# A change to a kernel

A Trainium2 kernel in Tile. Each change is traced through the code before it is run; then its result is given, and at the end why.

## The inputs

From the reference program:

~~~python
kernel_name = 'mk_hybrid_d1_jaxref_r8_591ad9'
~~~

The reference program's inputs, by name, type and shape:

~~~text
L0_attn_a_hidden_states: float32 [8, 512, 128]
L0_attn_a_ln_weight: float32 [128]
L0_attn_a_ln_bias: float32 [128]
L0_attn_a_k_weight: float32 [512, 128]
L0_attn_a_q_weight: float32 [512, 128]
L0_attn_a_bias: float32 [128]
L0_attn_b_w_qkv: float32 [384, 128]
L0_attn_b_w_out: float32 [128, 128]
L0_ffn_gate_w: float32 [128, 8]
L0_ffn_gate_b: float32 [8]
L0_ffn_w1: float32 [8, 128, 512]
L0_ffn_b1: float32 [8, 512]
L0_ffn_w2: float32 [8, 512, 128]
L0_ffn_b2: float32 [8, 128]
L0_ffn_ws1: float32 [128, 512]
L0_ffn_bs1: float32 [512]
L0_ffn_ws2: float32 [512, 128]
L0_ffn_bs2: float32 [128]
~~~

## The kernel

This version passes the check below. Parts that the changes do not touch are left out, as marked.

~~~python
import math
from contextlib import ExitStack
import concourse.bass as bass
import concourse.tile as tile
from concourse import mybir
from concourse.masks import make_identity
from concourse._compat import with_exitstack
F32 = mybir.dt.float32
F32R = mybir.dt.float32r
BF16 = mybir.dt.bfloat16
I32 = mybir.dt.int32
AF = mybir.ActivationFunctionType
ALU = mybir.AluOpType
AX = mybir.AxisListType
PSUM = bass.MemoryType.PSUM
SP = mybir.EngineType.SP
PE = mybir.EngineType.PE
ACT = mybir.EngineType.Activation
DVE = mybir.EngineType.DVE
POOL = mybir.EngineType.Pool
P = 128
NB = 8
T = 4
S = P * T
NT = NB * T
TOK = NB * S
I = 512
IC = I // P
E = 8
HID = 512
HC = HID // P
NH = 16
HD = P // NH
RT = 256
NTILE = 2 * TOK // RT + E - 1
REG = TOK + RT
ROWS = E * REG + (E - 1) * RT
CX = P + 2
# ... lines 39 to 42 left out
B_1 = B_2 + P
NW = B_1 + HC
S_MAX = 1.0 - 1e-06
LN_EPS = 1e-05
LN2_EPS = 1e-12
THREE = ((0, 0), (0, 1), (1, 0))
@with_exitstack
def model_kernel(
    ctx: ExitStack,
    tc: tile.TileContext,
    hidden: bass.AP,
    ln_w: bass.AP,
    ln_b: bass.AP,
    k_w: bass.AP,
    q_w: bass.AP,
    a_bias: bass.AP,
    w_qkv: bass.AP,
    w_out: bass.AP,
    gate_w: bass.AP,
    gate_b: bass.AP,
    w1: bass.AP,
    b1: bass.AP,
    w2: bass.AP,
    b2: bass.AP,
    ws1: bass.AP,
    bs1: bass.AP,
    ws2: bass.AP,
    bs2: bass.AP,
    out: bass.AP,
):
    nc = tc.nc
    const = ctx.enter_context(tc.tile_pool(name="const", bufs=1))
    work = ctx.enter_context(tc.tile_pool(name="work", bufs=2))
    small = ctx.enter_context(tc.tile_pool(name="small", bufs=3))
    ps_mm = ctx.enter_context(tc.tile_pool(name="ps_mm", bufs=3, space=PSUM))
    ps_y = ctx.enter_context(tc.tile_pool(name="ps_y", bufs=2, space=PSUM))
    ps_tr = ctx.enter_context(tc.tile_pool(name="ps_tr", bufs=2, space=PSUM))
# ... lines 80 to 86 stand in the diff
    kw = fixed([P, IC, P], "kw")
    nc.sync.dma_start(out=kw, in_=k_w.rearrange("(p c) d -> p c d", c=IC))
    load_x(1)
    lnw_bc = fixed([P, P], "lnw_bc")
    nc.sync.dma_start(out=lnw_bc, in_=ln_w.partition_broadcast(P))
    lnb_bc = fixed([P, P], "lnb_bc")
    nc.sync.dma_start(out=lnb_bc, in_=ln_b.partition_broadcast(P))
    bias_bc = fixed([P, P], "bias_bc")
    nc.sync.dma_start(out=bias_bc, in_=a_bias.partition_broadcast(P))
    qw = fixed([P, IC, P], "qw")
    nc.sync.dma_start(out=qw, in_=q_w.rearrange("(p c) d -> p c d", c=IC))
    for b in range(2, NB):
        load_x(b)
    gw_sb = fixed([P, E], "gw_sb")
    nc.sync.dma_start(out=gw_sb, in_=gate_w)
    gb_bc = fixed([P, E], "gb_bc")
    nc.sync.dma_start(out=gb_bc, in_=gate_b.partition_broadcast(P))
    b1_rows = fixed([(E + 1) * HC, P], "b1_rows")
    nc.sync.dma_start(out=b1_rows[: E * HC], in_=b1.rearrange("e (c p) -> (e c) p", p=P))
    nc.sync.dma_start(out=b1_rows[E * HC :], in_=bs1.rearrange("(c p) -> c p", p=P))
    ws1_sb = work.tile([P, HID], F32, tag="xn", name="ws1_sb")
    nc.sync.dma_start(out=ws1_sb, in_=ws1)
    ws2_sb = fixed([P, HC, P], "ws2_sb")
    nc.sync.dma_start(out=ws2_sb, in_=ws2.rearrange("(c p) d -> p c d", p=P))
    wr = fixed([P, E, NW], "wr")
    nc.sync.dma_start(out=wr[:, :, :W_2], in_=w1.rearrange("e d f -> d e f"))
    for e in range(E):
        nc.sync.dma_start(
            out=wr[:, e, W_2:B_2].rearrange("p (c d) -> p c d", c=HC),
            in_=w2[e].rearrange("(c p) d -> p c d", p=P),
        )
        nc.sync.dma_start(out=wr[:, e, B_2:B_1], in_=b2[e].partition_broadcast(P))
    bs2_bc = fixed([P, P], "bs2_bc")
    nc.sync.dma_start(out=bs2_bc, in_=bs2.partition_broadcast(P))
    wqkv_rows = fixed([P, 3, P], "wqkv_rows")
    nc.sync.dma_start(out=wqkv_rows, in_=w_qkv.rearrange("(j p) d -> p j d", p=P))
    wout_rows = fixed([P, P], "wout_rows")
    nc.sync.dma_start(out=wout_rows, in_=w_out)
    ident = fixed([P, P], "ident")
    make_identity(nc, ident)
    def constant(value, name, n=1):
        t = fixed([P, n], name)
# ... lines 129 to 135 stand in the diff
        for base, channel, pattern in (first, last):
            nc.gpsimd.affine_select(
                out=t, in_=t, compare_op=ALU.is_ge, fill=0.0, base=base,
                pattern=pattern, channel_multiplier=channel,
            )
    def numbers(shape, pattern, name, base=0, channel=0):
        t = fixed(shape, name)
        nc.gpsimd.iota(
            t, pattern=pattern, base=base, channel_multiplier=channel,
            allow_small_or_imprecise_dtypes=True,
        )
        return t
    before = fixed([P, P], "before", BF16)
    nc.gpsimd.memset(before, 1.0)
    nc.gpsimd.affine_select(
        out=before, in_=before, compare_op=ALU.is_ge, fill=0.0, base=-1,
        pattern=[[1, P]], channel_multiplier=-1,
    )
    ones = fixed([P, P], "ones", BF16)
    nc.gpsimd.memset(ones, 1.0)
    rank = numbers([P, E], [[-1, E]], "rank", base=E)
    expert = numbers([P, E], [[1, E]], "expert")
    region = numbers([P, E], [[REG, E]], "region")
    limits = numbers([P, TOK // RT], [[RT, TOK // RT]], "limits")
    tiles = numbers([P, NTILE], [[1, NTILE]], "tiles")
    tile_row = numbers([P, NTILE], [[RT, NTILE]], "tile_row")
    token2 = numbers([P, NB, T], [[2 * S, NB], [2, T]], "token2", channel=2 * T)
    upto = fixed([P, E, E], "upto")
    nc.gpsimd.memset(upto, 1.0)
    nc.gpsimd.affine_select(
        out=upto, in_=upto, compare_op=ALU.is_ge, fill=0.0, base=0,
        pattern=[[1, E], [-1, E]], channel_multiplier=0,
    )
    mask = fixed([P, NH, HD], "mask")
    nc.gpsimd.memset(mask, 1.0)
    within(mask, (0, 1, [[-HD, NH], [0, HD]]), (HD - 1, -1, [[HD, NH], [0, HD]]))
    own = fixed([P, E], "own")
    nc.gpsimd.memset(own, 1.0)
    within(own, (0, 1, [[-P // E, E]]), (P // E - 1, -1, [[P // E, E]]))
    row0 = numbers([P, 1], [[0, 1]], "row0", channel=PR)
    shift = fixed([P, E], "shift")
    nc.vector.tensor_scalar(shift, expert, float(REG - RT), None, op0=ALU.mult)
    nc.vector.tensor_mul(shift, shift, own)
    pad0 = fixed([P, 1], "pad0")
    nc.vector.tensor_reduce(pad0, shift, AX.X, ALU.add)
    nc.vector.tensor_add(pad0, pad0, row0)
    pad = fixed([P, PR, CX], "pad")
    nc.gpsimd.memset(pad, 0.0)
    to2 = numbers([P, PR], [[2, PR]], "to2", base=2 * (TOK + P * PR), channel=2 * PR)
    nc.vector.tensor_copy(pad[:, :, P], to2)
    xs = [nc.dram_tensor(f"xs{i}", [ROWS, CX], F32).ap() for i in range(2)]
    ys = [nc.dram_tensor(f"ys{i}", [YROWS, P], F32).ap() for i in range(2)]
    for i in range(2):
        nc.sync.dma_start(
            out=xs[i][E * REG :].rearrange("(p r) c -> p r c", r=PR),
            in_=pad[: (E - 1) * RT // PR],
        )
    nc.vector.tensor_scalar_add(pad[:, :, P], to2, float(-2 * P * PR))
    def transposes(sources, name):
        n = sources[0].shape[0]
        pt = ps_tr.tile([P, S], F32, tag="tr", name=f"tr_{name}")
        for j, src in enumerate(sources):
            nc.tensor.transpose(pt[:, j * P : j * P + n], src, ident[:n, :n])
        return pt[:, : (len(sources) - 1) * P + n]
# ... lines 200 to 310 stand in the diff
            for c in range(IC):
                nc.tensor.matmul(
# ... lines 313 to 328 stand in the diff
    gw_hl = fixed([P, 2, E], "gw_hl", F32R)
    ws1_hl = fixed([P, 2, HID], "ws1_hl", F32R)
    def lay_out():
        parts(gw_hl, gw_sb)
        parts(ws1_hl, ws1_sb)
        nc.vector.tensor_copy(b1T, transposes([b1_rows], "b1"))
        nc.vector.tensor_copy(
            wr[:, :, B_1:], b1T[:, : E * HC].rearrange("p (e c) -> p e c", c=HC)
        )
        nc.gpsimd.tensor_add(
            wr[:, :, B_2:B_1], wr[:, :, B_2:B_1], bs2_bc[:, None, :].to_broadcast([P, E, P])
        )
        nc.scalar.copy(
            wqkvT.rearrange("p j d -> p (j d)"),
            transposes([wqkv_rows[:, j] for j in range(3)], "wqkv"),
        )
        nc.vector.tensor_copy(woutT, transposes([wout_rows], "wout"))
    mid = ctx.enter_context(tc.tile_pool(name="mid", bufs=2))
    tops = fixed([P, 2, NT], "tops")
    probs = fixed([P, 2, NT], "probs")
    count = fixed([P, E], "count", BF16)
    x_hl = {}
    def scatter(group, dst, rows, src):
        i = nc.gpsimd.indirect_dma_start(
            out=dst[:], out_offset=bass.IndirectOffsetOnAxis(ap=rows, axis=0),
            in_=src, in_offset=None,
# ... lines 355 to 394 stand in the diff
            )
        first_largest(0)
        nc.vector.scalar_tensor_tensor(
            lg, in0=oh[:, 0], scalar=-3e38, in1=lg, op0=ALU.mult, op1=ALU.add
        )
        first_largest(1)
        both = small.tile(full, BF16, tag="both", name=f"both_{name}")
# ... lines 402 to 410 stand in the diff
        )
# ... lines 412 to 432 stand in the diff
        hT = mid.tile([P, HC, S], F32, tag="hTs", name=f"hTs_{name}")
        for c in range(HC):
            h_ps = ps_mm.tile([P, S], F32, tag="mm", name=f"hs_{name}_{c}")
            for n, (i, j) in enumerate(THREE):
                nc.tensor.matmul(
                    h_ps, lhsT=ws1_hl[:, i, c * P : (c + 1) * P], rhs=hl[:, j],
# ... lines 439 to 445 stand in the diff
                nc.tensor.matmul(
# ... lines 447 to 453 stand in the diff
        c_ps = ps_one.tile([P, E], F32, tag="one", name=f"c_{layer}")
        nc.tensor.matmul(c_ps, lhsT=ones, rhs=count, start=True, stop=True)
        cnt = fresh([P, E], "cnt")
        nc.vector.tensor_copy(cnt, c_ps)
        pads = fresh([P, E], "pads")
        nc.vector.tensor_mul(pads, cnt, own)
        pad1 = fresh([P, 1], "pad1")
        nc.vector.tensor_reduce(pad1, pads, AX.X, ALU.add)
        pad_row = fresh([P, 1], "pad_row", I32)
        nc.vector.tensor_add(pad_row, pad1, pad0)
        scatter(f"to_experts{layer}", xs[layer], pad_row, pad.rearrange("p r c -> p (r c)"))
        M = TOK // RT
        over = fresh([P, E, M], "over")
        nc.vector.tensor_tensor(
            over, cnt[:, :, None].to_broadcast([P, E, M]),
            limits[:, None, :].to_broadcast([P, E, M]), ALU.is_gt,
        )
        nt = fresh([P, E], "nt")
        nc.vector.tensor_reduce(nt, over, AX.X, ALU.add)
        ends = fresh([P, E, E], "ends")
        nc.vector.tensor_mul(ends, upto, nt[:, None, :].to_broadcast([P, E, E]))
        end = fresh([P, E], "end")
        nc.vector.tensor_reduce(end, ends, AX.X, ALU.add)
        full = [P, NTILE, E]
        past = fresh(full, "past")
        nc.vector.tensor_tensor(
            past, tiles[:, :, None].to_broadcast(full), end[:, None, :].to_broadcast(full),
            ALU.is_ge,
        )
        of = fresh([P, NTILE], "of")
        nc.vector.tensor_reduce(of, past, AX.X, ALU.add)
        nc.vector.tensor_mul(past, past, nt[:, None, :].to_broadcast(full))
        begin = fresh([P, NTILE], "begin")
        nc.vector.tensor_reduce(begin, past, AX.X, ALU.add)
        where = fresh([P, 2, NTILE], "where", I32)
        nc.vector.tensor_scalar_min(where[:, 0], of, float(E - 1))
        r = fresh([P, NTILE], "r")
        nc.vector.scalar_tensor_tensor(
            r, in0=of, scalar=float(REG), in1=tile_row, op0=ALU.mult, op1=ALU.add
        )
        nc.vector.scalar_tensor_tensor(
            where[:, 1], in0=begin, scalar=float(-RT), in1=r, op0=ALU.mult, op1=ALU.add
        )
        return of, where
    def routed(layer, of, where, ring):
        def fetch(i):
            why = "computed on the chip, in range for any counts"
            r = nc.values_load(
                where[0:1, 1, i : i + 1], engines=[SP], min_val=0, max_val=ROWS - RT,
                skip_runtime_bounds_check_because=why,
            )
            e = nc.values_load(
                where[0:1, 0, i : i + 1], engines=[SP], min_val=0, max_val=E - 1,
                skip_runtime_bounds_check_because=why,
            )
            xt = ring.tile([P, 2, CX], F32, tag="xt", name=f"xt_{layer}_{i}", bufs=5)
            nc.sync.dma_start(
                out=xt, in_=xs[layer][bass.ds(r, RT)].rearrange("(p j) c -> p j c", j=2)
            )
            ws = ring.tile([P, NW], F32, tag="ws", name=f"ws_{layer}_{i}", bufs=5)
            nc.sync.dma_start(out=ws, in_=wr[:, bass.ds(e, 1)].rearrange("p a n -> p (a n)"))
            return xt, ws
        def output_part(i, j, xt, ws, hT, y_ps, y):
            for c in range(HC):
                nc.tensor.matmul(
                    y_ps[:, j], lhsT=hT[:, c, j * P : (j + 1) * P],
                    rhs=ws[:, W_2 + c * P : W_2 + (c + 1) * P],
                    start=(c == 0), stop=(c == HC - 1),
                )
        def send(i, j, ws, y_ps, y, to):
            nc.vector.tensor_add(y[:, j], y_ps[:, j], ws[:, B_2:B_1])
            scatter(f"to_tokens{layer}", ys[layer], to[:, j : j + 1], y[:, j])
        def hidden_part(i, m, w_hl, hl):
            h_ps = ps_mm.tile([P, 2, RT], F32, tag="mm", name=f"h_{layer}_{i}_{m}")
            for q in range(2):
                c = 2 * m + q
                for n, (a, v) in enumerate(THREE):
                    nc.tensor.matmul(
                        h_ps[:, q], lhsT=w_hl[:, a, c * P : (c + 1) * P], rhs=hl[:, v],
                        start=(n == 0), stop=(n == 2),
                    )
            return h_ps
# ... lines 536 to 542 stand in the diff
        def split(i):
            w_hl[i] = ring.tile([P, 2, HID], F32R, tag="w_hl", name=f"w_hl_{layer}_{i}")
            parts(w_hl[i], fetched[i][1][:, :W_2])
        def turned(i):
            xt = fetched[i][0]
            return transposes([xt[:, j, :P] for j in range(2)], f"t{layer}_{i}")
        def turn(i, pt):
            t_hl[i] = ring.tile([P, 2, RT], F32R, tag="t_hl", name=f"t_hl_{layer}_{i}")
            parts(t_hl[i], pt)
        with tc.manual_schedule(engines={PE, ACT, DVE}):
            turn(0, turned(0))
            split(0)
            for i in range(NTILE + 1):
                p = i - 1
                if i + AHEAD < NTILE:
                    fetched[i + AHEAD] = fetch(i + AHEAD)
                if i < NTILE:
                    hT[i] = ring.tile([P, HC, RT], F32, tag="hT", name=f"hT_{layer}_{i}")
                    h0 = hidden_part(i, 0, w_hl[i], t_hl[i])
                if i + 1 < NTILE:
                    pt = turned(i + 1)
                if p >= 0:
                    xt, ws = fetched[p]
                    y_ps = ps_y.tile([P, 2, P], F32, tag="y", name=f"y_{layer}_{p}")
                    y = ring.tile([P, 2, P], F32, tag="yo", name=f"yo_{layer}_{p}", bufs=3)
                    to = ring.tile([P, 2], I32, tag="to", name=f"to_{layer}_{p}", bufs=3)
                    output_part(p, 0, xt, ws, hT[p], y_ps, y)
                if i < NTILE:
                    h1 = hidden_part(i, 1, w_hl[i], t_hl[i])
                if p >= 0:
                    output_part(p, 1, xt, ws, hT[p], y_ps, y)
                if i < NTILE:
                    gelu(i, 0, h0, fetched[i][1], hT[i])
                if p >= 0:
                    nc.vector.scalar_tensor_tensor(
                        to, in0=xt[:, :, P + 1], scalar=of[:, p : p + 1], in1=xt[:, :, P],
                        op0=ALU.not_equal, op1=ALU.add,
                    )
                if i + 1 < NTILE:
                    turn(i + 1, pt)
                    split(i + 1)
                if p >= 0:
                    send(p, 0, ws, y_ps, y, to)
                if i < NTILE:
                    gelu(i, 1, h1, fetched[i][1], hT[i])
                if p >= 0:
# ... lines 589 to 595 stand in the diff
    def fetch_y(layer, b, pool):
        y = pool.tile([P, T, 2, P], F32, tag="y2", name=f"y2_{layer}_{b}", bufs=3)
        nc.sync.dma_start(
            out=y,
            in_=ys[layer][2 * S * b : 2 * S * (b + 1)].rearrange(
                "(p t k) d -> p t k d", t=T, k=2
            ),
        )
        return y
    def combine(layer, b, y):
        for t in range(T):
            i = b * T + t
            for k in range(2):
                nc.vector.scalar_tensor_tensor(
# ... lines 610 to 632 stand in the diff
        for m in range(T // 2):
            kv_ps = ps_mm.tile([P, 2, 2 * P], F32, tag="mm", name=f"kv_ps_{b}_{m}")
            for r in range(2):
                t = 2 * m + r
                nc.tensor.matmul(
                    kv_ps[:, r], lhsT=xnT[:, t * P : (t + 1) * P],
                    rhs=wqkvT[:, 1:3].rearrange("p j d -> p (j d)"), start=True, stop=True,
# ... lines 640 to 645 stand in the diff
                m_ps, lhsT=kf[:, t], rhs=vv[:, t], start=(t == 0), stop=(t == T - 1)
            )
        kvx = pool.tile([P, P + NH], F32, tag="kvx", name=f"kvx_{b}")
        nc.vector.tensor_mul(kvx[:, :P], m_ps[:, :P], mask2)
# ... lines 650 to 655 stand in the diff
            for r in range(2):
                t = 2 * m + r
                nc.tensor.matmul(
                    n_ps[:, r, : P + NH], lhsT=qf[:, t * P : (t + 1) * P], rhs=kvx,
                    start=True, stop=True,
                )
            den = small.tile([P, 2, NH], F32, tag="den", name=f"den_{b}_{m}")
            nc.vector.tensor_scalar_max(den, n_ps[:, :, P : P + NH], 1e-06)
            nc.vector.reciprocal(den, den)
            for r in range(2):
                nc.vector.tensor_mul(
                    ao[:, 2 * m + r].rearrange("p (h e) -> p h e", e=HD),
# ... lines 668 to 715 stand in the diff
        softmax()
        for b in range(NB):
            combine(1, b, fetch_y(1, b, opool))
            nc.sync.dma_start(out=out[b].rearrange("(p t) d -> p t d", t=T), in_=x[b])
_INS = [
    "L0_attn_a_hidden_states",
    "L0_attn_a_ln_weight",
    "L0_attn_a_ln_bias",
    "L0_attn_a_k_weight",
    "L0_attn_a_q_weight",
    "L0_attn_a_bias",
    "L0_attn_b_w_qkv",
    "L0_attn_b_w_out",
    "L0_ffn_gate_w",
    "L0_ffn_gate_b",
    "L0_ffn_w1",
    "L0_ffn_b1",
    "L0_ffn_w2",
    "L0_ffn_b2",
    "L0_ffn_ws1",
    "L0_ffn_bs1",
    "L0_ffn_ws2",
    "L0_ffn_bs2",
]
_OUTS = [((8, 512, 128), "float32")]
def kernel(**inputs):
    import numpy as _np
    import concourse.bacc as _bacc
    import concourse.tile as _tile
    from concourse import mybir as _mybir
    from concourse.bass_utils import run_bass_kernel_spmd as _run
    nc = _bacc.Bacc("TRN2", target_bir_lowering=False, num_devices=1)
    arrays, args = {}, []
    for name in _INS:
        a = _np.ascontiguousarray(inputs[name])
        arrays[f"in_{name}_dram"] = a
        args.append(
            nc.dram_tensor(
                f"in_{name}_dram", a.shape, _mybir.dt.from_np(a.dtype), kind="ExternalInput"
            ).ap()
        )
    for i, (shape, dtype) in enumerate(_OUTS):
        dt = _mybir.dt.from_np(_np.dtype(dtype))
        args.append(nc.dram_tensor(f"out_{i}_dram", shape, dt, kind="ExternalOutput").ap())
    with _tile.TileContext(nc) as tc:
        model_kernel(tc, *args)
    r = _run(nc, [arrays], core_ids=[0])
    return r.results[0]["out_0_dram"]
~~~

## The check

Each version is built for the chip and then run in the instruction-level simulator with its race detector on. The run must end, and the outputs must be finite and agree with the reference within bounds. A version can fail by a data race, a semaphore race, a deadlock, NaN or inf, wrong values, a read of memory that it has not written, or a refusal by the build. The simulator fills memory that was never written with NaN and refuses most reads of bytes that still belong to an earlier tile. Tile gives a tile its slot at its first write; tiles of one tag take their slots in the order in which the code first writes them, while other ready work may be reordered; a deadlock over slots is found when the kernel is built.

## Change 1, to the kernel above

~~~diff
--- before.py
+++ after.py
@@ -80,7 +80,8 @@
     ps_one = ctx.enter_context(tc.tile_pool(name="ps_one", bufs=1, space=PSUM))
     def fixed(shape, name, dt=F32):
         return const.tile(shape, dt, tag=name, name=name)
-    x = [fixed([P, T, P], f"x{b}") for b in range(NB)]
+    pairs = [fixed([P, 2, T, P], f"x{g}") for g in range(NB // 2)]
+    x = [pairs[b // 2][:, b % 2] for b in range(NB)]
     def load_x(b):
         nc.sync.dma_start(out=x[b], in_=hidden[b].rearrange("(p t) d -> p t d", t=T))
     load_x(0)
@@ -129,7 +130,9 @@
         nc.gpsimd.memset(t, value)
         return t
     one = constant(1.0, "one")
-    half = constant(-0.5, "half", T)
+    half = constant(-0.5, "half", 2 * T)
+    zero = constant(0.0, "zero")
+    scrap = fixed([P, 1], "scrap")
     alpha = (2.0 / math.pi) ** 1.125
     sq_bias = constant(alpha * math.pi / 4.0, "sq_bias")
     def within(t, first, last):
@@ -200,111 +203,119 @@
     def parts(dst, src):
         nc.scalar.copy(dst[:, 0], src)
         nc.vector.tensor_sub(dst[:, 1], src, dst[:, 0].bitcast(F32))
-    def inverse_root(r, src, floor, name):
+    def inverse_root(r, src, floor=None):
         if floor is not None:
             nc.vector.tensor_scalar_max(r, src, floor)
             src = r
         nc.gpsimd.tensor_tensor(r, src, half[:, : r.shape[-1]], op=ALU.pow)
+    def column(what, name, n=T):
+        return small.tile([P, n], F32, tag=f"{what}{n}", name=f"{what}_{name}")
+    def stats(srcs, name):
+        n = len(srcs)
+        st = small.tile([P, n, 6], F32, tag=f"bnst{n}", name=f"st_{name}")
+        mv = small.tile([P, n, 2], F32, tag=f"mv{n}", name=f"mv_{name}")
+        for i, src in enumerate(srcs):
+            nc.vector.bn_stats(st[:, i], src)
+        for i in range(n):
+            nc.vector.bn_aggr(mv[:, i], st[:, i])
+        return mv
+    def inverse_std(mv, name):
+        r = column("rstd", name, mv.shape[1])
+        nc.vector.tensor_scalar_add(r, mv[:, :, 1], LN_EPS)
+        inverse_root(r, r)
         return r
-    def stats(xb, name):
-        st = small.tile([P, T, 6], F32, tag="bnst", name=f"st_{name}")
-        mv = small.tile([P, T, 2], F32, tag="mv", name=f"mv_{name}")
-        for t in range(T):
-            nc.vector.bn_stats(st[:, t], xb[:, t])
-            nc.vector.bn_aggr(mv[:, t], st[:, t])
-        return mv
-    def column(what, name):
-        return small.tile([P, T], F32, tag=what, name=f"{what}_{name}")
-    def layer_norm(dst, xb, name):
-        mv = stats(xb, name)
-        r = column("rstd", name)
-        nc.vector.tensor_scalar_add(r, mv[:, :, 1], LN_EPS)
-        inverse_root(r, r, None, name)
-        for t in range(T):
-            nc.vector.tensor_scalar(
-                dst[:, t], xb[:, t], mv[:, t, 0:1], r[:, t : t + 1],
-                op0=ALU.subtract, op1=ALU.mult,
-            )
-    last = []
-    def in_turn(*args, **kwargs):
-        if not last:
-            last.append(nc.scalar.activation(*args, **kwargs))
-            return
-        with tc.issue_after(last[-1].ins):
-            last.append(nc.scalar.activation(*args, **kwargs))
+    def normalise(engine, dsts, srcs, mv, r):
+        for i, (dst, src) in enumerate(zip(dsts, srcs)):
+            engine.tensor_scalar(
+                dst, src, mv[:, i, 0:1], r[:, i : i + 1], op0=ALU.subtract, op1=ALU.mult
+            )
+    def tokens(t, blocks):
+        return [t[:, j, i] for j in range(len(blocks)) for i in range(T)]
     kT = fixed([P, IC, P], "kT")
     def keys():
-        ksq = work.tile([P, IC, P], F32, tag="sq", name="ksq")
+        ksq = spool.tile([P, IC, P], F32, tag="sq", name="ksq", bufs=1)
         nc.scalar.activation(ksq, kw, AF.Square)
         kss = column("ss", "k")
         nc.vector.tensor_reduce(kss, ksq, AX.X, ALU.add)
-        rk = inverse_root(column("rn", "k"), kss, 1e-24, "k")
+        rk = column("rn", "k")
+        inverse_root(rk, kss, 1e-24)
+        yield
         for c in range(IC):
             nc.vector.tensor_scalar_mul(kw[:, c], kw[:, c], rk[:, c : c + 1])
         nc.vector.tensor_copy(
             kT.rearrange("p c i -> p (c i)"), transposes([kw[:, c] for c in range(IC)], "k")
         )
-    def queries(b):
-        mean = column("mean", f"q{b}")
-        nc.vector.tensor_reduce(mean, x[b], AX.X, ALU.add)
-        nc.vector.tensor_scalar_mul(mean, mean, -1.0 / P)
-        q = work.tile([P, T, P], F32, tag="q", name=f"q_{b}")
-        for t in range(T):
-            nc.vector.tensor_scalar_add(q[:, t], x[b][:, t], mean[:, t : t + 1])
-        mv = stats(q, f"q{b}")
-        r = column("rstd", f"q{b}")
+        yield
+    def queries(g):
+        n = 2 * T
+        wide = [P, 2, T, P]
+        name = f"q{g}"
+        q = spool.tile(wide, F32, tag="q", name=f"q_{g}", bufs=2)
+        nc.vector.tensor_sub(q, pairs[g], pairs[g][:, :, :, 0:1].to_broadcast(wide))
+        rows = tokens(q, range(2))
+        mv = stats(rows, name)
+        r = column("rstd", name, n)
         nc.vector.tensor_scalar(
             r, mv[:, :, 1], LN2_EPS, LN2_EPS * LN_EPS, op0=ALU.mult, op1=ALU.add
         )
         nc.vector.tensor_add(r, r, mv[:, :, 1])
-        inverse_root(r, r, None, f"q{b}")
-        for t in range(T):
-            nc.vector.tensor_scalar(
-                q[:, t], q[:, t], mv[:, t, 0:1], r[:, t : t + 1],
-                op0=ALU.subtract, op1=ALU.mult,
-            )
-        wide = [P, T, P]
-        nc.gpsimd.tensor_mul(q, q, lnw_bc[:, None, :].to_broadcast(wide))
-        nc.gpsimd.tensor_add(q, q, lnb_bc[:, None, :].to_broadcast(wide))
-        sq = work.tile(wide, F32, tag="sq", name=f"sqq_{b}")
-        ss = column("ss", f"q{b}")
-        for t in range(T):
+        inverse_root(r, r)
+        nc.vector.tensor_add(
+            pairs[g], pairs[g], bias_bc[:, None, None, :].to_broadcast(wide)
+        )
+        yield
+        normalise(nc.gpsimd, rows, rows, mv, r)
+        nc.gpsimd.tensor_mul(q, q, lnw_bc[:, None, None, :].to_broadcast(wide))
+        nc.gpsimd.tensor_add(q, q, lnb_bc[:, None, None, :].to_broadcast(wide))
+        yield
+        sq = spool.tile([P, P], F32, tag="sq1", name=f"sqq_{g}", bufs=1)
+        ss = column("ss", name, n)
+        for i, row in enumerate(rows):
             nc.vector.scalar_tensor_tensor(
-                sq[:, t], in0=q[:, t], scalar=1.0, in1=q[:, t], op0=ALU.mult, op1=ALU.mult,
-                accum_out=ss[:, t : t + 1],
-            )
-        rq = inverse_root(column("rn", f"q{b}"), ss, 1e-24, f"q{b}")
-        for t in range(T):
-            nc.vector.tensor_scalar_mul(q[:, t], q[:, t], rq[:, t : t + 1])
-        nc.gpsimd.tensor_add(x[b], x[b], bias_bc[:, None, :].to_broadcast(wide))
-        qT = work.tile([P, S], F32, tag="qT", name=f"qT_{b}")
-        nc.scalar.copy(qT, transposes([q[:, t] for t in range(T)], f"q{b}"))
-        return qT
-    def scores(pool, b, qT):
-        u = pool.tile([P, IC, S], F32, tag="u", name=f"u_{b}")
-        for c in range(IC):
-            s_ps = ps_mm.tile([P, S], F32, tag="mm", name=f"s_{b}_{c}")
-            nc.tensor.matmul(s_ps, lhsT=kT[:, c], rhs=qT, start=True, stop=True)
-            nc.vector.tensor_scalar(
-                u[:, c], s_ps, -S_MAX, S_MAX, op0=ALU.max, op1=ALU.min
-            )
-        return u
-    def weights(pool, blocks, us):
-        vs = [pool.tile([P, IC, S], F32, tag="v", name=f"v_{b}") for b in blocks]
-        for u, v in zip(us, vs):
-            in_turn(v, u, AF.Ln, bias=one, scale=1.0)
-            in_turn(u, u, AF.Ln, bias=one, scale=-1.0)
-            nc.vector.tensor_sub(u, v, u)
-        for u, v in zip(us, vs):
-            in_turn(u, u, AF.Tanh, scale=0.25)
-            in_turn(u, u, AF.Arctan)
-            in_turn(v, u, AF.Square, bias=sq_bias, scale=alpha)
-            in_turn(v, v, AF.Square)
-            in_turn(v, v, AF.Square)
+                sq, in0=row, scalar=1.0, in1=row, op0=ALU.mult, op1=ALU.mult,
+                accum_out=ss[:, i : i + 1],
+            )
+        rq = column("rn", name, n)
+        inverse_root(rq, ss, 1e-24)
+        yield
+        nc.vector.tensor_mul(
+            q.rearrange("p j t d -> p (j t) d"), q.rearrange("p j t d -> p (j t) d"),
+            rq[:, :, None].to_broadcast([P, n, P]),
+        )
+        qT = spool.tile([P, 2, S], F32, tag="qT", name=f"qT_{g}", bufs=1)
+        for j in range(2):
+            nc.scalar.copy(qT[:, j], transposes(rows[j * T : (j + 1) * T], f"q{g}_{j}"))
+        yield
+        for j in range(2):
+            b = 2 * g + j
+            us[b] = spool.tile([P, IC, S], F32, tag="u", name=f"u_{b}", bufs=3)
+            for c in range(IC):
+                s_ps = ps_mm.tile([P, S], F32, tag="mm", name=f"s_{b}_{c}")
+                nc.tensor.matmul(s_ps, lhsT=kT[:, c], rhs=qT[:, j], start=True, stop=True)
+                nc.vector.tensor_scalar(
+                    us[b][:, c], s_ps, -S_MAX, S_MAX, op0=ALU.max, op1=ALU.min
+                )
+            yield
+    us = {}
+    def logs(b):
+        v = spool.tile([P, IC, S], F32, tag="v", name=f"v_{b}", bufs=2)
+        nc.scalar.activation(v, us[b], AF.Ln, bias=one, scale=1.0)
+        nc.scalar.activation(us[b], us[b], AF.Ln, bias=one, scale=-1.0)
+        return v
+    def log_ratio(b, v):
+        nc.vector.tensor_sub(us[b], v, us[b])
+    def angle(b):
+        nc.scalar.activation(us[b], us[b], AF.Tanh, scale=0.25)
+        nc.scalar.activation(us[b], us[b], AF.Arctan)
+    def power(b, v, i):
+        if i == 0:
+            nc.scalar.activation(v, us[b], AF.Square, bias=sq_bias, scale=alpha)
+        elif i < 3:
+            nc.scalar.activation(v, v, AF.Square)
+        else:
             nc.vector.scalar_tensor_tensor(
-                v, in0=u, scalar=math.pi / 4.0, in1=v, op0=ALU.add, op1=ALU.mult
-            )
-        return vs
+                v, in0=us[b], scalar=math.pi / 4.0, in1=v, op0=ALU.add, op1=ALU.mult
+            )
     def mixed(b, v):
         x_ps = ps_y.tile([P, T, P], F32, tag="y", name=f"xps_{b}")
         for t in range(T):
@@ -313,16 +324,21 @@
                     x_ps[:, t], lhsT=v[:, c, t * P : (t + 1) * P], rhs=qw[:, c],
                     start=(c == 0), stop=(c == IC - 1),
                 )
-        sq = work.tile([P, T, P], F32, tag="sq", name=f"sqx_{b}")
+        yield
+        sq = spool.tile([P, T, P], F32, tag="sq", name=f"sqx_{b}", bufs=1)
         nc.scalar.activation(sq, x_ps, AF.Square)
+        yield
         ss = column("ss", f"x{b}")
         nc.vector.tensor_reduce(ss, sq, AX.X, ALU.add)
-        rx = inverse_root(column("rn", f"x{b}"), ss, 1e-24, f"x{b}")
+        rx = column("rn", f"x{b}")
+        inverse_root(rx, ss, 1e-24)
+        yield
         for t in range(T):
             nc.vector.scalar_tensor_tensor(
                 x[b][:, t], in0=x_ps[:, t], scalar=rx[:, t : t + 1], in1=x[b][:, t],
                 op0=ALU.mult, op1=ALU.add,
             )
+        yield
     b1T = fixed([P, (E + 1) * HC], "b1T")
     wqkvT = fixed([P, 3, P], "wqkvT")
     woutT = fixed([P, P], "woutT")
@@ -355,40 +371,51 @@
         ).ins
         tc.declare_no_dep(i, group=group, reason="each row is written once")
         tc.add_to_no_dep_group(group, i)
-    def dispatch(layer, b):
-        name = f"{layer}_{b}"
-        if b == 0:
+    def dispatch(layer, g):
+        name = f"{layer}_{g}"
+        n = 2 * T
+        if g == 0:
             nc.vector.memset(count, 0.0)
-        xn = mid.tile([P, T, CX], F32, tag="xn", name=f"xn_{name}", bufs=3)
-        layer_norm(xn[:, :, :P], x[b], name)
+        srcs = tokens(pairs[g], range(2))
+        mv = stats(srcs, name)
+        r = inverse_std(mv, name)
+        yield
+        xn = mid.tile([P, n, CX], F32, tag="xn", name=f"xn_{name}", bufs=2)
+        dsts = [xn[:, i, :P] for i in range(n)]
+        normalise(nc.gpsimd, dsts, srcs, mv, r)
         nc.gpsimd.tensor_scalar(
-            xn[:, :, P], token2[:, b], 1.0, None, op0=ALU.mult,
-        )
-        pt = transposes([xn[:, t, :P] for t in range(T)], name)
-        hl = mid.tile([P, 2, S], F32R, tag="hl", name=f"hl_{name}", bufs=4)
-        parts(hl, pt)
-        x_hl[b] = hl
-        full = [P, T, E]
-        ps = ps_one.tile([P, 3, T * E], F32, tag="one", name=f"one_{name}")
-        lg_ps = ps[:, :2].rearrange("p a n -> p (a n)").rearrange("p (t n) -> p t n", t=T)
-        for t in range(T):
+            xn[:, :, P], token2[:, 2 * g : 2 * g + 2].rearrange("p j t -> p (j t)"),
+            1.0, None, op0=ALU.mult,
+        )
+        yield
+        for j in range(2):
+            b = 2 * g + j
+            x_hl[b] = mid.tile([P, 2, S], F32R, tag="hl", name=f"hl_{layer}_{b}", bufs=4)
+            parts(x_hl[b], transposes(dsts[j * T : (j + 1) * T], f"{layer}_{b}"))
+            yield
+        full = [P, n, E]
+        ps = ps_one.tile([P, 3, n * E], F32, tag="one", name=f"one_{name}")
+        lg_ps = ps[:, :2].rearrange("p a n -> p (a n)").rearrange("p (t n) -> p t n", t=n)
+        for t in range(n):
             for i in range(2):
                 nc.tensor.matmul(
-                    lg_ps[:, t], lhsT=hl[:, i, t * P : (t + 1) * P],
+                    lg_ps[:, t],
+                    lhsT=x_hl[2 * g + t // T][:, i, t % T * P : (t % T + 1) * P],
                     rhs=gw_hl.rearrange("p a e -> p (a e)"), start=(i == 0), stop=(i == 1),
                 )
+        yield
         lg = small.tile(full, F32, tag="lg", name=f"lg_{name}")
         nc.vector.tensor_add(lg, lg_ps[:, :, :E], gb_bc[:, None, :].to_broadcast(full))
         nc.vector.tensor_add(lg, lg, lg_ps[:, :, E:])
-        oh = small.tile([P, 2, T, E], F32, tag="oh", name=f"oh_{name}")
+        oh = small.tile([P, 2, n, E], F32, tag="oh", name=f"oh_{name}")
         def first_largest(k):
-            top = tops[:, k, b * T : (b + 1) * T]
+            top = tops[:, k, g * n : (g + 1) * n]
             nc.vector.tensor_reduce(top, lg, AX.X, ALU.max)
             nc.vector.tensor_tensor(
                 oh[:, k], lg, top[:, :, None].to_broadcast(full), ALU.is_equal
             )
             nc.vector.tensor_mul(oh[:, k], oh[:, k], rank[:, None, :].to_broadcast(full))
-            best = column("best", f"{name}_{k}")
+            best = column("best", f"{name}_{k}", n)
             nc.vector.tensor_reduce(best, oh[:, k], AX.X, ALU.max)
             nc.vector.tensor_tensor(
                 oh[:, k], oh[:, k], best[:, :, None].to_broadcast(full), ALU.is_equal
@@ -402,9 +429,9 @@
         nc.vector.tensor_add(both, oh[:, 0], oh[:, 1])
         pre = small.tile(full, BF16, tag="pre", name=f"pre_{name}")
         nc.vector.tensor_copy(pre[:, 0], count)
-        for t in range(T - 1):
+        for t in range(n - 1):
             nc.vector.tensor_add(pre[:, t + 1], pre[:, t], both[:, t])
-        nc.vector.tensor_add(count, pre[:, T - 1], both[:, T - 1])
+        nc.vector.tensor_add(count, pre[:, n - 1], both[:, n - 1])
         place = ps[:, 2]
         nc.tensor.matmul(
             place, lhsT=before, rhs=both.rearrange("p t e -> p (t e)"), start=True, stop=False
@@ -412,21 +439,25 @@
         nc.tensor.matmul(
             place, lhsT=ones, rhs=pre.rearrange("p t e -> p (t e)"), start=False, stop=True
         )
+        first = small.tile(full, F32, tag="first", name=f"first_{name}")
+        nc.vector.tensor_mul(first, oh[:, 0], expert[:, None, :].to_broadcast(full))
+        nc.vector.tensor_reduce(xn[:, :, P + 1], first, AX.X, ALU.add)
+        yield
         row = small.tile(full, F32, tag="row", name=f"row_{name}")
         nc.vector.tensor_add(
-            row, place.rearrange("p (t e) -> p t e", t=T),
+            row, place.rearrange("p (t e) -> p t e", t=n),
             region[:, None, :].to_broadcast(full),
         )
-        sel = small.tile([P, 2, T, E], F32, tag="sel", name=f"sel_{name}")
-        nc.vector.tensor_mul(sel, oh, row[:, None].to_broadcast([P, 2, T, E]))
-        rows = small.tile([P, 2, T], I32, tag="rows", name=f"rows_{name}")
+        sel = small.tile([P, 2, n, E], F32, tag="sel", name=f"sel_{name}")
+        nc.vector.tensor_mul(sel, oh, row[:, None].to_broadcast([P, 2, n, E]))
+        rows = small.tile([P, 2, n], I32, tag="rows", name=f"rows_{name}")
         with nc.allow_low_precision(reason="whole numbers, one of them not zero"):
             nc.vector.tensor_reduce(rows, sel, AX.X, ALU.add)
-        nc.vector.tensor_mul(row, oh[:, 0], expert[:, None, :].to_broadcast(full))
-        nc.vector.tensor_reduce(xn[:, :, P + 1], row, AX.X, ALU.add)
-        for t in range(T):
+        yield
+        for t in range(n):
             for k in range(2):
                 scatter(f"to_experts{layer}", xs[layer], rows[:, k, t : t + 1], xn[:, t])
+        yield
     def shared(layer, b):
         name = f"{layer}_{b}"
         hl = x_hl[b]
@@ -439,7 +470,8 @@
                     start=(n == 0), stop=(n == 2),
                 )
             i = E * HC + c
-            in_turn(hT[:, c], h_ps, AF.Gelu, bias=b1T[:, i : i + 1])
+            nc.scalar.activation(hT[:, c], h_ps, AF.Gelu, bias=b1T[:, i : i + 1])
+            yield
         y_ps = ps_y.tile([P, T, P], F32, tag="y", name=f"ysh_{name}")
         for t in range(T):
             for c in range(HC):
@@ -447,7 +479,10 @@
                     y_ps[:, t], lhsT=hT[:, c, t * P : (t + 1) * P], rhs=ws2_sb[:, c],
                     start=(c == 0), stop=(c == HC - 1),
                 )
+            if t % 2:
+                yield
         nc.vector.tensor_add(x[b], y_ps, x[b])
+        yield
     def table(layer):
         def fresh(shape, what, dt=F32):
             return small.tile(shape, dt, tag=what, name=f"{what}_{layer}", bufs=1)
@@ -536,7 +571,7 @@
         def gelu(i, m, h_ps, ws, hT):
             for q in range(2):
                 c = 2 * m + q
-                in_turn(hT[:, c], h_ps[:, q], AF.Gelu, bias=ws[:, B_1 + c : B_1 + c + 1])
+                nc.scalar.activation(hT[:, c], h_ps[:, q], AF.Gelu, bias=ws[:, B_1 + c : B_1 + c + 1])
         AHEAD = 3
         fetched = {i: fetch(i) for i in range(AHEAD)}
         w_hl, t_hl, hT = {}, {}, {}
@@ -589,7 +624,7 @@
                     send(p, 1, ws, y_ps, y, to)
     def softmax():
         nc.vector.tensor_sub(probs[:, 1], tops[:, 1], tops[:, 0])
-        in_turn(probs[:, 1], probs[:, 1], AF.Exp)
+        nc.scalar.activation(probs[:, 1], probs[:, 1], AF.Exp)
         nc.vector.tensor_scalar_add(probs[:, 0], probs[:, 1], 1.0)
         nc.vector.reciprocal(probs[:, 0], probs[:, 0])
         nc.vector.tensor_mul(probs[:, 1], probs[:, 1], probs[:, 0])
@@ -610,23 +645,33 @@
                     x[b][:, t], in0=y[:, t, k], scalar=probs[:, k, i : i + 1], in1=x[b][:, t],
                     op0=ALU.mult, op1=ALU.add,
                 )
+    mask2 = mask.rearrange("p h e -> p (h e)")
     def feature_map(pool, dst, src, name):
-        neg = pool.tile(list(src.shape), F32, tag=f"neg{name[0]}", name=f"neg_{name}")
-        nc.vector.tensor_scalar_min(neg, src, 0.0)
-        in_turn(neg, neg, AF.Exp)
+        shape = list(src.shape)
+        e = pool.tile(shape, F32, tag=f"e{name[0]}", name=f"e_{name}")
+        nc.scalar.activation(e, src, AF.Exp)
+        r = pool.tile(shape, F32, tag=f"r{name[0]}", name=f"r_{name}")
+        nc.scalar.activation(r, src, AF.Relu)
         nc.vector.scalar_tensor_tensor(
-            dst, in0=src, scalar=0.0, in1=neg, op0=ALU.max, op1=ALU.add
-        )
-    mask2 = mask.rearrange("p h e -> p (h e)")
+            dst, in0=e, scalar=1.0, in1=r, op0=ALU.min, op1=ALU.add
+        )
     def linear_attention(b, pool):
-        xn = work.tile([P, T, P], F32, tag="q", name=f"xn3_{b}")
-        layer_norm(xn, x[b], f"c{b}")
-        xnT = work.tile([P, S], F32, tag="qT", name=f"xnT_{b}")
-        nc.scalar.copy(xnT, transposes([xn[:, t] for t in range(T)], f"c{b}"))
+        srcs = [x[b][:, t] for t in range(T)]
+        mv = stats(srcs, f"c{b}")
+        r = inverse_std(mv, f"c{b}")
+        yield
+        xn = pool.tile([P, T, P], F32, tag="xn3", name=f"xn3_{b}")
+        dsts = [xn[:, t] for t in range(T)]
+        normalise(nc.gpsimd, dsts, srcs, mv, r)
+        yield
+        xnT = pool.tile([P, S], F32, tag="xnT", name=f"xnT_{b}")
+        nc.scalar.copy(xnT, transposes(dsts, f"c{b}"))
+        yield
         q_ps = ps_mm.tile([P, S], F32, tag="mm", name=f"q_ps_{b}")
         nc.tensor.matmul(q_ps, lhsT=wqkvT[:, 0], rhs=xnT, start=True, stop=True)
         qf = pool.tile([P, S], F32, tag="qf", name=f"qf_{b}")
         feature_map(pool, qf, q_ps, f"q_{b}")
+        yield
         kf = pool.tile([P, T, P], F32, tag="kf", name=f"kf_{b}")
         vv = pool.tile([P, T, P + 1], F32, tag="vv", name=f"vv_{b}")
         nc.gpsimd.memset(vv[:, :, P : P + 1], 1.0)
@@ -640,6 +685,7 @@
                 )
             feature_map(pool, kf[:, 2 * m : 2 * m + 2], kv_ps[:, :, :P], f"k_{b}_{m}")
             nc.scalar.copy(vv[:, 2 * m : 2 * m + 2, :P], kv_ps[:, :, P:])
+            yield
         m_ps = ps_one.tile([P, P + 1], F32, tag="one", name=f"m_ps_{b}")
         for t in range(T):
             nc.tensor.matmul(
@@ -650,6 +696,7 @@
         ksum = small.tile([P, 1], F32, tag="ksum", name=f"ksum_{b}")
         nc.vector.tensor_copy(ksum, m_ps[:, P : P + 1])
         nc.vector.tensor_scalar_mul(kvx[:, P:], mask[:, :, 0], ksum)
+        yield
         ao = pool.tile([P, T, P], F32, tag="ao", name=f"ao_{b}")
         for m in range(T // 2):
             n_ps = ps_y.tile([P, 2, 2 * P], F32, tag="y", name=f"n_ps_{b}_{m}")
@@ -668,48 +715,141 @@
                     n_ps[:, r, :P].rearrange("p (h e) -> p h e", e=HD),
                     den[:, r, :, None].to_broadcast([P, NH, HD]),
                 )
+        yield
         aoT = pool.tile([P, S], F32, tag="aoT", name=f"aoT_{b}")
         nc.scalar.copy(aoT, transposes([ao[:, t] for t in range(T)], f"ao_{b}"))
+        yield
         y_ps = ps_y.tile([P, T, P], F32, tag="y", name=f"yc_{b}")
         for t in range(T):
             nc.tensor.matmul(
                 y_ps[:, t], lhsT=aoT[:, t * P : (t + 1) * P], rhs=woutT, start=True, stop=True
             )
         nc.vector.tensor_add(x[b], y_ps, x[b])
-    GB = 2
-    groups = [list(range(g, g + GB)) for g in range(0, NB, GB)]
-    with tc.tile_pool(name="spool", bufs=3) as spool:
-        keys()
-        us = {b: scores(spool, b, queries(b)) for b in groups[0]}
+        yield
+    def step(gen, n=1):
+        for _ in range(n):
+            next(gen, None)
+    G = NB // 2
+    with tc.tile_pool(name="spool", bufs=3) as spool, tc.manual_schedule(engines={PE, ACT, DVE}):
+        k, q = keys(), queries(0)
+        step(q)
+        step(k)
+        step(q)
+        step(k)
+        step(q, 4)
         lay_out()
-        for g, blocks in enumerate(groups):
-            vs = weights(spool, blocks, [us[b] for b in blocks])
-            if g + 1 < len(groups):
-                us = {b: scores(spool, b, queries(b)) for b in groups[g + 1]}
-            for b, v in zip(blocks, vs):
-                mixed(b, v)
-                dispatch(0, b)
-            if g >= 1:
-                for b in groups[g - 1]:
-                    shared(0, b)
-    where = table(0)
-    for b in groups[-1]:
-        shared(0, b)
+        d, sh = None, []
+        for g in range(G):
+            a, b = 2 * g, 2 * g + 1
+            va = logs(a)
+            if d:
+                step(d, 4)
+            log_ratio(a, va)
+            vb = logs(b)
+            if d:
+                step(d, 2)
+            for s in sh:
+                step(s, 2)
+            log_ratio(b, vb)
+            nc.scalar.activation(scrap, zero, AF.Arctan)
+            angle(a)
+            q = queries(g + 1) if g + 1 < G else iter(())
+            step(q)
+            power(a, va, 0)
+            power(a, va, 1)
+            power(a, va, 2)
+            step(q)
+            if d:
+                step(d)
+            power(a, va, 3)
+            ma, mb = mixed(a, va), mixed(b, vb)
+            step(ma)
+            angle(b)
+            step(q)
+            power(b, vb, 0)
+            step(ma)
+            power(b, vb, 1)
+            step(q)
+            power(b, vb, 2)
+            step(ma)
+            step(q, 2)
+            step(ma)
+            power(b, vb, 3)
+            step(mb)
+            sh = [shared(0, 2 * g - 2), shared(0, 2 * g - 1)] if g else []
+            for s in sh:
+                step(s, 4)
+            for s in sh:
+                step(s)
+            step(mb, 3)
+            for s in sh:
+                step(s)
+            if d:
+                step(d)
+            d = dispatch(0, g)
+            step(d)
+        step(d, 8)
+        for s in sh:
+            step(s, 2)
+        where = table(0)
+        for b in range(NB - 2, NB):
+            s = shared(0, b)
+            step(s, 8)
     with tc.tile_pool(name="ring0", bufs=2) as ring:
         routed(0, *where, ring)
-    with tc.tile_pool(name="apool", bufs=2) as apool:
+    with tc.tile_pool(name="apool", bufs=2) as apool, tc.manual_schedule(engines={PE, ACT, DVE}):
         softmax()
-        for g, blocks in enumerate(groups):
-            for b in blocks:
-                combine(0, b, fetch_y(0, b, apool))
-                linear_attention(b, apool)
-                dispatch(1, b)
-            if g >= 1:
-                for b in groups[g - 1]:
-                    shared(1, b)
-    where = table(1)
-    for b in groups[-1]:
-        shared(1, b)
+        ys2 = [fetch_y(0, b, apool) for b in range(2)]
+        la = []
+        for b in range(2):
+            combine(0, b, ys2[b])
+            la.append(linear_attention(b, apool))
+            step(la[b], 3)
+        d, sh = iter(()), [iter(())] * 2
+        for g in range(G):
+            A, B = la
+            step(A, 3)
+            step(d)
+            step(B, 3)
+            for s in sh:
+                step(s, 3)
+            step(A)
+            step(d, 2)
+            step(B)
+            step(d)
+            step(A)
+            sh = [shared(1, b) for b in (2 * g - 4, 2 * g - 3)] if g >= 2 else [iter(())] * 2
+            step(d)
+            step(B)
+            step(sh[0], 2)
+            step(d)
+            step(A)
+            step(sh[0], 2)
+            step(B)
+            if g + 1 < G:
+                ys2 = [fetch_y(0, b, apool) for b in (2 * g + 2, 2 * g + 3)]
+            step(A)
+            step(B)
+            step(sh[1], 2)
+            if g + 1 < G:
+                for j in range(2):
+                    b = 2 * g + 2 + j
+                    combine(0, b, ys2[j])
+                    la[j] = linear_attention(b, apool)
+                    step(la[j])
+                for j in range(2):
+                    step(la[j], 2)
+            step(sh[1], 2)
+            step(d)
+            d = dispatch(1, g)
+            step(d)
+        for s in sh:
+            step(s, 4)
+        step(d, 8)
+        where = table(1)
+        for b in range(NB - 4, NB):
+            s = shared(1, b)
+            step(s, 8)
     with tc.tile_pool(name="ring1", bufs=2) as ring:
         routed(1, *where, ring)
     with tc.tile_pool(name="opool", bufs=2) as opool:
~~~

### Trace

1. The diff in order.
   - `x` becomes four tiles `pairs[g]` [P,2,T,P], with views `x[b]`.
   - `half` grows to 8 columns; `zero` and `scrap` are new.
   - `stats`, `column` and `normalise` take row lists; `in_turn` goes.
   - `keys`, `queries`, `mixed`, `dispatch`, `shared` and `linear_attention` become generators. `queries` and `dispatch` handle two blocks (n = 8).
   - Tags `sq`, `q`, `qT` move from `work` to `spool`; `sq1`, `xn3`, `xnT`, `e*`, `r*`, `first` are new. `u` has 3 slots, `v` 2, `xn` 2.
   - `feature_map` uses Exp and Relu.
   - The drivers run under `manual_schedule` for PE, ACT and DVE.

2. Views and names. `pairs[b // 2][:, b % 2]` gives block 5 as `pairs[2][:, 1]`. `load_x` fills every half, so `tensor_sub(q, pairs[g], ...)` reads written bytes. No `in_turn`, `layer_norm`, `groups` or `GB` use survives: gelu, softmax, weights, shared, `feature_map`, `dispatch`, `linear_attention` and the drivers are all edited. `us = {}` is set before any generator runs. The `rstd` tile is filled by `tensor_scalar_add` before `inverse_root(r, r)`, and `half[:, :8]` has 8 columns. These close.

3. Step counts.
   - `queries` yields 6 times: stats, normalise, squares, transpose, two scores. The prologue gives 1+1+4; the loop gives 1+1+1+1+2.
   - `keys` yields twice, and `kT` is complete before `step(q, 4)` reaches the scores.
   - `mixed` yields 4; `ma` gets 1+1+1+1 and `mb` 1+3.
   - `dispatch` yields 8; in layer 0 it gets 1, then 4+2+1+1, and the last gets `step(d, 8)`. In layer 1 it gets 1, then 1+2+1+1+1+1.
   - `shared` yields 7 (four gelus, two output halves, the add): 4+1+1, then `step(s, 2)`; in layer 1, 4+3.
   - `linear_attention` yields 10: 3, then 3+1+1+1+1.

   No work is dropped.

4. Could `u` deadlock with 3 slots? In trip g, `us[a]` and `us[b]` are live and step 5 of `queries` takes the third. Step 6 needs the slot of `us[a]`. Its last reader is `power(a, va, 3)` on DVE, issued earlier than `step(q, 2)`. For `v`, `logs` of the next trip needs `va`, last read by the matmuls of `step(ma)`; also earlier. The single `qT` slot is finished in step 6, and the `sq` slot passes from `ma`'s reduce to `mb`'s Square in order. Closed.

5. Could `ps_y`, with 2 slots, block for ever? At g=1: `step(mb)` holds one bank; the sh0 output matmuls take the other; the sh1 output matmuls want a third while `mb`'s add is issued later. PE stops there. `mb` still needs Square on ACT, a reduce on DVE, pow on Pool and an add on DVE. ACT has only the eight gelus before it, fed by hidden matmuls that PE issued before the blocked one. DVE has `power(b, vb, 3)` before it, fed by ACT. None needs the blocked matmul, so `mb`'s bank frees and PE goes on. Later, sh0 and sh1 hold both banks until `step(s, 2)` of trip 2. Before that point only `d` runs on PE, with tags `tr` and `one`; the next `step(ma)` comes after the adds. On the last trip the adds come before `table(0)`. No cycle.

6. `ps_one`, one slot: `dispatch` holds it from step 5 (logits) to step 7 (row); `m_ps` lives inside step 7 of `linear_attention`. In layer 1 the order is A to 7, d to 4, B to 7, d to 5, A to 8, d to 6, B to 8, d to 7. Both `m_ps` uses end before the logits take the bank. `c_ps` follows `step(d, 8)`. Closed.

7. `hl`, 4 slots. Layer 1, trip 3: `d` writes hl 4 and 5; hl 2 and 3 are still to be read by `shared`; hl 0 and 1 were last read by hidden matmuls in trip 2. Four are live. At the tail hl 6 and 7 take the slots of 2 and 3, whose hidden matmuls precede. `hTs` holds sh0 and sh1 only. `x_hl[2*g-4]` was set one trip earlier. Closed.

8. PSUM shapes. `ps` is 3·64·4 = 768 bytes, inside a 2 KiB bank. `lg_ps[:, t]` has 16 columns, matching `gw_hl`'s 2·8; `place` has 64, matching `both`. By the Trainium skill's PSUM page a first matmul clears the bits of the whole bank, not the data. Each logit pair closes before the next opens, and `place` opens after `both`, which derives from the logits read. So no open group is cut and no sum is lost.

9. Operand legality. `normalise` on Pool reads `xn`, `q`, `mv`, `r` and `pairs`, all SBUF. Exp and Relu read PSUM on ACT; the DVE op then has two SBUF inputs `e` and `r`. The [P,2,T,P] operands have three free dimensions, as `sel` already has. That Pool takes two [P,1] scalars is not stated by the Trainium skill; nothing printed contradicts it.

10. Values. Layer norm ignores a per-row shift, so subtracting element 0 instead of the mean leaves q's normalised form alone. The bias add follows the read of `pairs[g]` into q. min(exp,1)+relu equals the old exp(min)+max. `first` reaches column P+1 of `xn` before the scatter in step 8. `tops` columns g·8 match `b * T + t`; layer 1 overwrites them after `softmax` has filled `probs`. No difference appears.

11. Space. `work` loses 12 KiB. `spool` goes from 48 to 24+16+8+4+2+0.5 = 54.5 KiB; `mid` gains about 2 KiB and `small` about 3. The net during `spool` is close to zero. `apool` comes to about 53 KiB, below `spool`'s 54.5. Closed.

12. Weighing. Counts, slots, banks and values close. The riskiest new access is the sh1 output matmul needing a third `ps_y` bank; it closes through `step(mb, 3)`, whose instructions sit on ACT, DVE and Pool and depend only on earlier PE work. A pass is the forecast; the remaining doubt is the builder's handling of that held slot and of Pool's pointer scalars.

Verdict before the run: it passes the check (chance of passing: 81 in 100).

### Result

The version passed the check.

## Why change 1 passed

A near version deadlocked:

~~~text
DeadlockException: Deadlock detected!
Tile n_ps_6_0_5357 (needed by I-5358, InstMatmult from kernel.py::705) is waiting for a slot of tag 'y' of pool 'ps_y' (bufs=2); all of that tag's slots are held by ysh_1_0_5269, ysh_1_1_5286.
If the tiles on a line above must be live at the same time, raise bufs= for their tag or give some of them another tag.
  line 902, in kernel: with _tile.TileContext(nc) as tc:
~~~

From that version to this one:

~~~diff
--- before.py
+++ after.py
@@ -813,5 +813,5 @@
             step(B, 3)
             for s in sh:
-                step(s, 2)
+                step(s, 3)
             step(A)
             step(d, 2)
@@ -819,6 +819,4 @@
             step(d)
             step(A)
-            for s in sh:
-                step(s, 2)
             sh = [shared(1, b) for b in (2 * g - 4, 2 * g - 3)] if g >= 2 else [iter(())] * 2
             step(d)
~~~

The tightest place is the layer 1 loop and the tag `y` of `ps_y`, with `bufs=2`. By then each `shared` generator has had its four gelu steps. Its next three are two output halves into `ysh` and `nc.vector.tensor_add(x[b], y_ps, x[b])`, the last reader of that tile.

This version runs `step(s, 3)` for each generator, so its add is issued before `step(A)` reaches its eighth stage, where `n_ps` asks for a slot. At most one `ysh` waits for its add while the other is being written, and no add stands behind `n_ps`.

The near version ran `step(s, 2)` there. Both `ysh` tiles were written and neither read. The adds came from the second `for s in sh:` / `step(s, 2)`, after the `step(A)` that writes `n_ps`. The message shows this in trip g = 3: `n_ps_6_0` belongs to block A = 6, and `ysh_1_0` and `ysh_1_1` to `shared(1, 0)` and `shared(1, 1)`, made in trip 2. Under `manual_schedule` the DVE work of `n_ps` stands before those adds, so the wait is a cycle.

The rule is in the code and the message: when all of a tag's slots are held, the holders' last reads must not all stand, in their engines' order, behind work that needs the tile waiting for a slot. Layer 0 shows the limit: there the second `ysh` waits for `mb`'s slot and `mb`'s add is issued later, but nothing before that add needs the waiting tile.

The trace in hindsight. The forecast was right, but no step tests the tightest place. Step 3's count "in layer 1, 4+3" holds the deciding fact: the 3 includes the add. It is used only to show that no work is dropped. Step 5 follows `ps_y` through layer 0, correctly, and never asks who holds it when layer 1 writes `n_ps`; step 12's "slots, banks" therefore claims more than was traced, and its riskiest access lies in layer 0.

Step 11 has one false number: "`small` about 3". The shapes with three slots add 4608 bytes, 4.5 KiB; the net is then a gain of about 1 KiB. Step 1 is wrong that `column` takes a row list: it takes a count, `n`. Step 9 is wrong that `normalise` reads `xn`: it only writes it.

Step 9's doubt about Pool's two [P,1] scalars was fair; the build and simulator accept them. A run on the chip: not run.

To carry over. When generators are interleaved by hand over a PSUM tag with few slots, list for every phase which tiles hold the slots when the next tile of that tag is first written, and check that for at least one holder neither its last read nor anything that read waits for, on any engine, stands, in its engine's order, behind work that needs that next tile.
